# A change to a kernel

A Trainium2 kernel in raw Bass. Each change is traced through the code before it is run; then its result is given, and at the end why.

## The inputs

From the reference program:

~~~python
kernel_name = 'mk_early_fusion_d1_tok_img1024_r4_94a5b7'
~~~

The reference program's inputs, by name, type and shape:

~~~text
x: float32 [64, 3, 96, 96]
txt: float32 [64, 77, 256]
L0_tok_W: float32 [256, 768]
L0_tok_b: float32 [256]
L0_tok_cls_token: float32 [1, 1, 256]
L0_tok_pos_enc: float32 [1, 37, 256]
L0_attn_Wq: float32 [256, 256]
L0_attn_bq: float32 [256]
L0_attn_Wk: float32 [256, 256]
L0_attn_bk: float32 [256]
L0_attn_Wv: float32 [256, 256]
L0_attn_bv: float32 [256]
L0_attn_Wo: float32 [256, 256]
L0_attn_bo: float32 [256]
L0_ffn_gate_w: float32 [8, 256]
L0_ffn_w_gate: float32 [8, 128, 256]
L0_ffn_w_up: float32 [8, 128, 256]
L0_ffn_w_down: float32 [8, 256, 128]
~~~

## The kernel

This version passes the check below. Parts that the changes do not touch are left out, as marked.

~~~python
from contextlib import ExitStack
import numpy as np
import concourse.bass as bass
from concourse import mybir
F32 = mybir.dt.float32
F32R = mybir.dt.float32r
BF16 = mybir.dt.bfloat16
I32 = mybir.dt.int32
U32 = mybir.dt.uint32
ALU = mybir.AluOpType
ACT = mybir.ActivationFunctionType
AX_X = mybir.AxisListType.X
P = 128
IMAGES = 64
PAIRS = IMAGES // 2
PATCHES = 36
# ... lines 17 to 20 left out
D = 256
KC = D // P
FEAT = 768
FC = FEAT // P
# ... lines 25 to 33 left out
QW = 256
PT = IMAGES * PATCHES // P
POS_TILES = 9
SEL_W = P + PATCHES + 1
POS_N, POS_LOW = PATCHES + 3, 64
POS_K = POS_LOW + 48
TILES = (TOKENS + EXPERTS * (P - 1)) // P
NO_TOKEN = 1 << 20
LN_EPS = 1e-5
Z_EPS = 1e-6
CONSTS = {
    "c_ident": (P, P), "c_earlier": (TOK, TOK), "c_mask": (P, KVW), "c_weight8": (TOK, EXPERTS),
    "c_region": (P, 2 * EXPERTS), "c_regcol": (EXPERTS, 1), "c_tri": (EXPERTS, 2 * EXPERTS),
}
CONST_W = sum(w for _, w in CONSTS.values())
SLOT_W = TILES * EXPERTS + TILES
ROW_SETS = [range(0, 1), range(1, 2), range(2, 3), range(3, 4), range(4, 6), *(range(n, min(n + 3, 32)) for n in range(6, 32, 3))]
# ... lines 51 to 56 stand in the diff
        self.n = unroll * m + c
    def __add__(self, k):
        return Turn(self.m, self.c + k, self.unroll)
    def __sub__(self, k):
        return Turn(self.m, self.c - k, self.unroll)
    def had(self, back):
        return not self.fixed or self.n - back >= 0
    def within(self, count):
        return not self.fixed or 0 <= self.n < count
    def upto(self, back=0, per=1):
        return per * (self.n - back + 1)
    def slot(self, ring):
        return self.c % ring
    def rounds(self, ring, back=0):
        return self.m * (self.unroll // ring) + (self.c - back) // ring + 1
def build(nc, x, txt, w_tok, pos, wq, bq, wkgv, wo, wo_rows, bias, bv, bo_col, wgu, wdown, ids, consts, slots, out):
    scratch = nc.dram_tensor("sorted_rows", (EXPERTS * REGION + P, ROW), F32, kind="Internal").ap()
    with ExitStack() as ctx:
        def sb(name, shape, dt=F32, at=ctx):
            return at.enter_context(nc.sbuf_tensor(name, shape, dt))
        def parts(name, shape, at=ctx):
            return sb(name + "_hi", shape, F32R, at), sb(name + "_lo", shape, F32R, at)
        def ps(name, shape):
            return ctx.enter_context(nc.psum_tensor(name, shape, F32))
        def sem(name):
            return ctx.enter_context(nc.semaphore(name))
        rows_all = sb("rows_all", [P, TILES, ROW])
        wq_hi, wq_lo = parts("wq", [P, KC, D])
        wkgv_hi, wkgv_lo = parts("wkgv", [P, KC, KGW + D])
        wo_hi, wo_lo = parts("wo", [P, KC, KGW])
        wgu_hi, wgu_lo = parts("wgu", [P, EXPERTS, KC, 2 * INNER])
# ... lines 88 to 91 left out
        bias_bf = sb("bias_bf", [P, BIAS_W], BF16)
# ... lines 93 to 101 left out
        con, at = {}, 0
# ... lines 103 to 109 left out
        wdown_hi, wdown_lo = parts("wdown", [P, EXPERTS, D])
# ... lines 111 to 116 left out
        spread1 = sb("spread1", [TOK, 8, 2])
        xn = sb("xn", [TOK, 2, D])
        xnT_hi, xnT_lo = parts("xnT", [P, 2, KC, QW])
        held = sb("held", [EXPERTS, 1])
        held_i = sb("held_i", [EXPERTS, 1], I32)
        tiles_i = sb("tiles_i", [EXPERTS, 1], I32)
        tiles_f = sb("tiles_f", [EXPERTS, 1])
        ends = sb("ends", [1, 2 * EXPERTS])
        tail_at = sb("tail_at", [1, EXPERTS], I32)
        past = sb("past", [1, TILES, EXPERTS])
        past_n = sb("past_n", [1, TILES, EXPERTS])
        slot_e = sb("slot_e", [1, TILES])
        slot_s = sb("slot_s", [1, TILES])
        slot_r = sb("slot_r", [1, TILES])
        slot_r2 = sb("slot_r2", [1, TILES])
# ... lines 132 to 138 stand in the diff
            w_tok_hi, w_tok_lo = parts("w_tok", [P, FC, D], room)
            bias_s = sb("bias_s", [BIAS_R, BIAS_W], at=room)
            bo_s = sb("bo_s", [P, KC, BIAS_R], at=room)
            average = sb("average", [P, P], at=room)
        with ExitStack() as room:
            q_exp = sb("q_exp", [P, KC, 2 * TOK], at=room)
            q_relu = sb("q_relu", [P, KC, 2 * TOK], at=room)
            qT = sb("qT", [P, KC, 2 * TOK], at=room)
            k_exp = sb("k_exp", [TOK, 2, D], at=room)
            k_sb = sb("k_sb", [TOK, 2, D], at=room)
            gate_part = sb("gate_part", [TOK, 4, 2, EXPERTS], at=room)
            v_sb = sb("v_sb", [TOK, 2, KC, KVW], at=room)
            kv_sb = sb("kv_sb", [P, 2, KC, KVW], at=room)
            den = sb("den", [TOK, 2, HEADS], at=room)
            z = sb("z", [TOK, 2, HEADS], at=room)
            attn = sb("attn", [TOK, 2, D], at=room)
            attnT_hi, attnT_lo = parts("attnT", [P, KC, 2 * TOK], room)
# ... lines 156 to 166 left out
            first = sb("first", [TOK, 2], at=room)
# ... lines 168 to 173 left out
        with ExitStack() as room:
            xs = sb("xs", [P, 4, D], at=room)
            xsT_hi, xsT_lo = parts("xsT", [P, 4, KC, P], room)
            silu_g = sb("silu_g", [P, 2, INNER], at=room)
            act_u = sb("act_u", [P, 2, INNER], at=room)
            actT_hi, actT_lo = parts("actT", [P, 2, P], room)
# ... lines 180 to 183 left out
        X_UNIT = FC * P
        sizes = [4 * X_UNIT, FC * D, KC * (KGW + D), KC * D, KC * KGW, KC * D]
        starts = [sum(sizes[:n]) for n in range(len(sizes) + 1)]
        assert starts[-1] <= staging.shape[1]
        x_in, w_tok_raw, wkgv_raw, wq_raw, wo_raw, wo_rows_s = (staging[:, a:b] for a, b in zip(starts, starts[1:]))
# ... lines 189 to 200 left out
        gate_mean, wo_gates, bo_gate = b_v[:, 0:EXPERTS], b_v[:, EXPERTS:3 * EXPERTS], b_v[0:BIAS_R, 3 * EXPERTS:4 * EXPERTS]
# ... lines 202 to 206 left out
        def b_tile(banks, t, width, start=0):
            return banks[t.slot(2)][:, start:start + width]
# ... lines 209 to 212 left out
        s_weights = sem("s_weights")
# ... lines 214 to 226 left out
        x_hi_ready = sem("x_hi_ready")
        x_lo_ready = sem("x_lo_ready")
        unit_done = sem("unit_done")
# ... lines 230 to 249 left out
        affine_ready = sem("affine_ready")
        kvm_done = sem("kvm_done")
        kv_ready = sem("kv_ready")
        apply_done = sem("apply_done")
        den_done = sem("den_done")
        z_done = sem("z_done")
        attn_ready = sem("attn_ready")
        turn_attn_done = sem("turn_attn_done")
        attnT_hi_ready = sem("attnT_hi_ready")
        attnT_lo_ready = sem("attnT_lo_ready")
        wo_done = sem("wo_done")
        h2_ready = sem("h2_ready")
        stats2_done = sem("stats2_done")
        mv2_ready = sem("mv2_ready")
        rstd2_step = sem("rstd2_step")
        gate_step = sem("gate_step")
# ... lines 266 to 271 stand in the diff
        top_n_ready = sem("top_n_ready")
        ranked_ready = sem("ranked_ready")
        first_ready = sem("first_ready")
        chosen_ready = sem("chosen_ready")
        so_far_ready = sem("so_far_ready")
        tanh_ready = sem("tanh_ready")
        rank_done = sem("rank_done")
        place_ready = sem("place_ready")
        field_step = sem("field_step")
        scattered = [sem(f"scattered{k}") for k in range(4)]
        down_hi_ready = sem("down_hi_ready")
        down_lo_ready = sem("down_lo_ready")
        table_pe = sem("table_pe")
        table_step = sem("table_step")
        table_ready = sem("table_ready")
        tail_zeroed = sem("tail_zeroed")
        row_loaded = [sem(f"row_loaded{k}") for k in range(4)]
        xs_ready = sem("xs_ready")
        turn_x_done = sem("turn_x_done")
        xsT_hi_ready = sem("xsT_hi_ready")
        xsT_lo_ready = sem("xsT_lo_ready")
        gu_done = sem("gu_done")
        silu_ready = sem("silu_ready")
        act_ready = sem("act_ready")
        turn_a_done = sem("turn_a_done")
        actT_hi_ready = sem("actT_hi_ready")
        actT_lo_ready = sem("actT_lo_ready")
        down_done = sem("down_done")
# ... lines 300 to 306 stand in the diff
        GU_STEP, DOWN_STEP = 18, 26
        EXPERTS_AT = 18
        def ahead(eng, value):
            return value if isinstance(value, int) else eng.to_reg(value)
        def straight(steps, step):
            for i in steps:
                step(Turn(0, i))
        def zero_tails(eng, experts):
            eng.wait_ge(table_ready, 1)
            tail = [eng.alloc_register(f"tail{e}") for e in experts]
            eng.reg_load(tail, tail_at[0:1, experts[0]:experts[-1] + 1])
            for register in tail:
                at = eng.snap(register, min_val=0, max_val=EXPERTS * REGION - P)
                eng.dma_start(scratch[bass.ds(at, P), :], tail_rows[:]).then_inc(tail_zeroed, 16)
        def units(eng, unit, order):
            for what in order:
# ... lines 323 to 330 left out
        def row_pieces(pairs):
            pieces = []
            for image in range(2 * pairs[0], 2 * pairs[-1] + 2):
                first, end = image * PATCHES, (image + 1) * PATCHES
                for t in range(first // P, (end - 1) // P + 1):
                    pieces.append((image, t, max(first, t * P), min(end, (t + 1) * P)))
# ... lines 337 to 344 left out
        def _(sp):
            def load_unit(u):
                k = u.slot(4)
                if u.had(4):
                    sp.wait_ge(x_lo_ready, u.upto(4))
                sp.dma_start(x_in[:, k * X_UNIT:(k + 1) * X_UNIT], x[bass.ds(u.n, 1)]).then_inc(x_loaded[k], 16)
            def load_text(n):
                p = Turn(0, n)
                if p.had(2):
                    sp.wait_ge(mv1_ready, p.upto(2))
                sp.dma_start(rows_all[CLS_AT + 1:TOK, 2 * n:2 * n + 2, 0:D],
                             txt[:, 2 * n:2 * n + 2]).then_inc(s_in[p.slot(2)], 16)
            def patch_rows(k):
                for image, t, first, end in row_pieces(ROW_SETS[k]):
                    at = first - image * PATCHES
                    sp.wait_ge(patches_ready, t + 1)
                    sp.dma_start(rows_all[at:at + end - first, image, 0:D],
                                 patch_out[first - t * P:end - t * P, t]).then_inc(patch_in[k], 16)
            def cls_rows(n):
                half = slice(n * IMAGES // 2, (n + 1) * IMAGES // 2)
# ... lines 365 to 367 left out
            W_HALF = FC // 2 * D
            sp.dma_start(pos_s[:], pos).then_inc(s_pos, 16)
            sp.dma_start(w_tok_raw[:, 0:W_HALF], w_tok[:, 0:W_HALF]).then_inc(s_tokw, 16)
            load_unit(Turn(0, 0))
            sp.dma_start(w_tok_raw[:, W_HALF:], w_tok[:, W_HALF:]).then_inc(s_tokw2, 16)
            load_unit(Turn(0, 1))
            for n in (2, 3):
                load_unit(Turn(0, n))
            sp.dma_start(con_s[:], consts).then_inc(s_const, 16)
            sp.dma_start(ids_s[:], ids).then_inc(s_const, 16)
            sp.dma_start(slots_s[:], slots).then_inc(s_const, 16)
            sp.dma_start(bq_s[:], bq).then_inc(s_small, 16)
            sp.dma_start(bv_s[:], bv).then_inc(s_small, 16)
            load_unit(Turn(0, 4))
            sp.dma_start(wkgv_raw, wkgv).then_inc(s_weights, 16)
            load_unit(Turn(0, 5))
            sp.dma_start(wo_rows_s, wo_rows).then_inc(s_weights, 16)
# ... lines 385 to 391 stand in the diff
            cls_rows(0)
            load_unit(Turn(0, 8))
            load_unit(Turn(0, 9))
            load_unit(Turn(0, 10))
            patch_rows(0)
            load_text(0)
            load_unit(Turn(0, 11))
            patch_rows(1)
            load_text(1)
            load_unit(Turn(0, 12))
            load_unit(Turn(0, 13))
            patch_rows(2)
            load_unit(Turn(0, 14))
            load_unit(Turn(0, 15))
            patch_rows(3)
# ... lines 407 to 415 left out
            sp.wait_ge(x_lo_ready, PT)
# ... lines 417 to 442 left out
            def load_tile(t, again):
                k = t.slot(4)
# ... lines 445 to 457 left out
        def _(pool):
            G = nc.gpsimd
            def rstd1_of(p):
# ... lines 461 to 467 left out
                G.tensor_scalar(ve1[:, 0, :], mv1[:, p % 2, :, 1], LN_EPS, None, ALU.add).then_inc(rstd1_step, 1)
                G.tensor_scalar(ve1[:, 1, :], mv1[:, p % 2, :, 0], -1.0, None, ALU.mult).then_inc(rstd1_step, 1)
                pool.wait_ge(rstd1_step, 5 * p + 2)
                G.tensor_tensor(rstd1[:, k, :], ve1[:, 0, :], half_neg[0:TOK, :], ALU.pow).then_inc(rstd1_step, 1)
                pool.wait_ge(rstd1_step, 5 * p + 3)
                G.tensor_tensor(shift1[:, k, :], ve1[:, 1, :], rstd1[:, k, :], ALU.mult).then_inc(rstd1_step, 1)
                G.tensor_tensor(spread1[:, k, :], ve1[:, 0, :], rstd1[:, k, :], ALU.mult).then_inc(rstd1_step, 1)
            def rstd2_of(p):
# ... lines 476 to 481 left out
                G.tensor_scalar(ve2[:, 0, :], mv2[:, k, :, 1], LN_EPS, None, ALU.add).then_inc(rstd2_step, 1)
                G.tensor_scalar(ve2[:, 1, :], mv2[:, k, :, 0], -1.0, None, ALU.mult).then_inc(rstd2_step, 1)
                pool.wait_ge(rstd2_step, 5 * p + 2)
                G.tensor_tensor(rstd2[:, k, :], ve2[:, 0, :], half_neg[0:TOK, :], ALU.pow).then_inc(rstd2_step, 1)
                pool.wait_ge(rstd2_step, 5 * p + 3)
                G.tensor_tensor(shift2[:, k, :], ve2[:, 1, :], rstd2[:, k, :], ALU.mult).then_inc(rstd2_step, 1)
                pool.wait_ge(rstd1_step, 5 * p + 5)
                G.tensor_tensor(ratio[:], spread1[:, p % 8, :], rstd2[:, k, :], ALU.mult).then_inc(rstd2_step, 1)
            def top_value(p):
# ... lines 491 to 494 left out
                G.tensor_tensor(top_n[:, p % 2, :], top[:, p % 2, :], ratio[:], ALU.mult).then_inc(top_n_ready, 1)
            def count_chosen(p):
# ... lines 497 to 500 left out
                G.tensor_tensor(so_far[0:TOK, (p + 1) % 2], so_far[0:TOK, p % 2], chosen[:, p % 2],
                                ALU.add).then_inc(so_far_ready, 1)
            def scatter(p):
# ... lines 504 to 506 left out
                G.tensor_scalar(route_w[:], tanh_top[:, p % 2, :], 1.0, 0.5, ALU.add, ALU.mult).then_inc(field_step, 1)
                G.tensor_copy(rows[:, k, :, ID].bitcast(I32), ids_s[:, 2 * p:2 * p + 2]).then_inc(field_step, 1)
                pool.wait_ge(field_step, 5 * p + 1)
                G.tensor_tensor(rows[:, k, :, GAIN], route_w[:], rstd2[:, k, :], ALU.mult).then_inc(field_step, 1)
                G.tensor_tensor(rows[:, k, :, SHIFT], route_w[:], shift2[:, k, :], ALU.mult).then_inc(field_step, 1)
                pool.wait_ge(place_ready, p + 1)
                G.tensor_copy(place[:, k, :], place_f[:, k, :]).then_inc(field_step, 1)
                pool.wait_ge(field_step, 5 * p + 5)
                for b in range(2):
                    G.indirect_dma_start(
                        out=scratch[0:EXPERTS * REGION, :],
                        out_offset=bass.IndirectOffsetOnAxis(ap=place[:, k, b:b + 1], axis=0),
                        in_=rows[:, k, b, :], in_offset=None).then_inc(scattered[k], 16)
            def step(i):
                if 0 <= i - 3:
                    rstd2_of(i - 3)
                if 0 <= i - 4:
                    scatter(i - 4)
                if 0 <= i + 2 < PAIRS:
                    rstd1_of(i + 2)
# ... lines 527 to 532 stand in the diff
            pool.wait_ge(s_posb, 2)
            pool.wait_ge(patches_ready, PT)
            for i in range(PAIRS + 1):
                step(i)
            count_chosen(PAIRS - 2)
            rstd2_of(PAIRS - 2)
            top_value(PAIRS - 2)
            scatter(PAIRS - 3)
            rstd2_of(PAIRS - 1)
            count_chosen(PAIRS - 1)
            top_value(PAIRS - 1)
            scatter(PAIRS - 2)
            scatter(PAIRS - 1)
            def tile_step(j):
                if (j - 1).within(TILES):
                    t = j - 1
                    until, until2 = ahead(pool, 16 * t.rounds(4)), ahead(pool, 16 * t.rounds(4, 4))
                    pool.wait_ge(s_prep, 1)
                    pool.wait_ge(row_loaded[t.slot(4)], until)
                    if t.had(4):
                        pool.wait_ge(stored[t.slot(4)], until2)
                    G.tensor_copy(result_id[:, t.slot(4):t.slot(4) + 1],
                                  rows_all[:, bass.ds(t.n, 1), ID].bitcast(I32)).then_inc(id_copied, 1)
                if (j - 2).within(TILES):
                    t = j - 2
                    k = t.slot(4)
                    until = ahead(pool, t.upto())
                    pool.wait_ge(s_prep, 1)
                    pool.wait_ge(id_copied, until)
                    pool.wait_ge(result_ready, until)
                    G.indirect_dma_start(
                        out=out, out_offset=bass.IndirectOffsetOnAxis(ap=result_id[:, k:k + 1], axis=0),
                        in_=result[:, k, :], in_offset=None,
                        bounds_check=TOKENS - 1, oob_is_err=False).then_inc(stored[k], 16)
            straight(STEPS_B, tile_step)
        @block.scalar
        def _(act):
            S = nc.scalar
# ... lines 571 to 579 stand in the diff
                act.wait_ge(s_expert_w, 32 * EXPERTS)
                at = e * (GU + DOWN)
                S.copy(wgu_hi[:, e].rearrange("p k d -> p (k d)"), expert_raw[:, at:at + GU]).then_inc(gu_hi_ready, 1)
            def down_high(n):
                for e in (2 * n, 2 * n + 1):
                    at = e * (GU + DOWN) + GU
                    last = S.copy(wdown_hi[:, e], expert_raw[:, at:at + DOWN])
                last.then_inc(down_hi_ready, 2)
            def attention_high(p):
                act.wait_ge(turn_attn_done, p + 1)
                if p >= 1:
                    act.wait_ge(wo_done, p)
                S.copy(attnT_hi[:], turned()).then_inc(attnT_hi_ready, 1)
            def tanh(p):
                act.wait_ge(top_n_ready, p + 1)
                if p >= 2:
                    act.wait_ge(field_step, 5 * (p - 1))
                S.activation(tanh_top[:, p % 2, :], top_n[:, p % 2, :], ACT.Tanh, scale=0.5).then_inc(tanh_ready, 1)
            def normalised(p):
# ... lines 599 to 601 left out
                for b in range(2):
                    last = S.activation(xn[:, b, :], rows_all[0:TOK, 2 * p + b, 0:D], ACT.Identity,
                                        bias=shift1[:, p % 8, b:b + 1], scale=rstd1[:, p % 8, b:b + 1])
                last.then_inc(xn_ready, 1)
            def keys(p):
# ... lines 607 to 609 left out
                S.copy(gate_part[:, p % 4], b_kg[0:TOK, :, D:KGW]).then_inc(gate_part_ready, 1)
                if p >= 1:
                    act.wait_ge(k_ready, p)
                S.activation(k_exp[:], b_kg[0:TOK, :, 0:D], ACT.Exp, bias=one_neg[0:TOK, :]).then_inc(kv_parts, 1)
            def denominators(p):
# ... lines 615 to 618 left out
                S.activation(den[:].rearrange("p b (k h) -> p b k h", k=KC), heads[:, :, :, P:KVW], ACT.Identity,
                             bias=z_eps[0:TOK, :]).then_inc(den_done, 1)
            def tokens_high(p):
# ... lines 622 to 624 left out
                S.copy(xnT_hi[:, p % 2, :, 0:2 * TOK], turned()).then_inc(xnT_hi_ready, 1)
            def queries(p):
# ... lines 627 to 629 left out
                for c in range(KC):
                    at = b_w[:, c, 0:2 * TOK]
                    S.activation(q_exp[:, c, :], at, ACT.Exp, bias=bq_s[:, c:c + 1])
                    last = S.activation(q_relu[:, c, :], at, ACT.Relu, bias=bq_s[:, c:c + 1])
# ... lines 634 to 651 left out
                if 0 <= i:
                    queries(i)
            def w_tok_part(h, arrived):
                half, at = slice(h * FC // 2, (h + 1) * FC // 2), slice(h * FC // 2 * D, (h + 1) * FC // 2 * D)
                act.wait_ge(arrived, 16)
                S.copy(w_tok_hi[:, half].rearrange("p f d -> p (f d)"), w_tok_raw[:, at]).then_inc(w_hi, 1)
            def positions(n):
                act.wait_ge(pos_done, n + 2)
                S.copy(posb[:, 2 * n:2 * n + 2].rearrange("p t d -> p (t d)"), pos_bank(n)).then_inc(posb_ready, 1)
            def positions_last():
                act.wait_ge(pos_done, 1)
                S.copy(posb[:, POS_TILES - 1], pos_bank(4)[:, 0:D]).then_inc(posb_ready, 1)
                S.copy(cls_row[:], pos_bank(4)[0:1, D:2 * D]).then_inc(posb_ready, 1)
            def weight_high(n):
                act.wait_ge(s_weights, 16 * WEIGHT_DMAS)
# ... lines 667 to 672 stand in the diff
            unit(Turn(0, 1))
            positions_last()
            positions(0)
            unit(Turn(0, 2))
            positions(1)
            positions(2)
            unit(Turn(0, 3))
            positions(3)
            for n in range(4, PT):
                unit(Turn(0, n))
                if 12 <= n < 15:
                    weight_high(n - 12)
            act.wait_ge(s_small, 16 * SMALL_DMAS)
            step(-1)
            for i in range(PAIRS):
# ... lines 688 to 696 left out
            S.activation(silu_ahead[:], bq_s[:, 0:1], ACT.Silu)
            def tile_step(j):
                if j.within(TILES):
                    t = j
                    act.wait_ge(gu_done, t.upto())
                    S.activation(silu_g[:, t.slot(2)], b_tile(b_gu, t, INNER), ACT.Silu).then_inc(silu_ready, 1)
                if (j + 2).within(TILES):
                    t = j + 2
                    act.wait_ge(turn_x_done, t.upto())
                    S.copy(xsT_hi[:, t.slot(4)], b_tile(b_x, t, KC * P).rearrange("p (k t) -> p k t", k=KC)).then_inc(xsT_hi_ready, 1)
                if (j - 1).within(TILES):
                    t = j - 1
                    act.wait_ge(turn_a_done, t.upto())
                    if t.had(2):
                        act.wait_ge(down_done, t.upto(2))
                    S.copy(actT_hi[:, t.slot(2)], b_tile(b_a, t, P)).then_inc(actT_hi_ready, 1)
                if (j + 4).within(TILES):
                    t = j + 4
                    until = ahead(act, t.upto())
                    act.wait_ge(s_small, 16)
                    act.wait_ge(affine_ready, until)
                    S.activation(xs[:, t.slot(4)], rows_all[:, bass.ds(t.n, 1), 0:D], ACT.Identity,
                                 bias=affine[:, t.slot(4), 0:1], scale=affine[:, t.slot(4), 1:2]).then_inc(xs_ready, 1)
            straight(STEPS_B, tile_step)
        @block.vector
        def _(dve):
            V = nc.vector
            def low(to, whole, high):
                return V.tensor_tensor(to, whole, high.bitcast(F32), ALU.subtract)
            V.memset(tail_rows[:, 0:ID], 0.0)
            V.memset(tail_rows[:, ID:].bitcast(I32), NO_TOKEN)
# ... lines 728 to 734 stand in the diff
                half, at = slice(h * FC // 2, (h + 1) * FC // 2), slice(h * FC // 2 * D, (h + 1) * FC // 2 * D)
                dve.wait_ge(w_hi, h + 1)
                low(w_tok_lo[:, half].rearrange("p f d -> p (f d)"), w_tok_raw[:, at],
                    w_tok_hi[:, half].rearrange("p f d -> p (f d)")).then_inc(w_lo, 1)
            def position():
                for k in range(2):
                    V.memset(xnT_hi[:, k, :, 2 * TOK:].bitcast(F32), 0.0)
                    last = V.memset(xnT_lo[:, k, :, 2 * TOK:].bitcast(F32), 0.0)
                last.then_inc(s_posb, 1)
                dve.wait_ge(s_pos, 16)
                V.tensor_copy(pos_r[:], pos_s[:]).then_inc(pos_split, 1)
                dve.wait_ge(pos_split, 1)
                low(pos_r[POS_LOW:, SEL_W:], pos_s[POS_LOW:, SEL_W:], pos_r[POS_LOW:, SEL_W:]).then_inc(pos_split, 1)
            def tables():
                dve.wait_ge(s_const, 16 * CONST_DMAS)
                V.tensor_copy(earlier[:], con["c_earlier"])
                for k in range(2):
                    last = V.tensor_copy(so_far[:, k], con["c_region"].rearrange("p (b e) -> p b e", b=2))
                last.then_inc(s_posb, 1)
            def patches_out(t):
                dve.wait_ge(unit_done, t.upto())
                if t.n < POS_TILES:
                    dve.wait_ge(posb_ready, t.n // 2 + 3 if t.n < POS_TILES - 1 else 1)
                V.tensor_tensor(patch_out[:, t.n], patch_bank(t), posb[:, t.n % POS_TILES], ALU.add).then_inc(patches_ready, 1)
# ... lines 759 to 766 stand in the diff
                for b in range(2):
                    last = V.bn_stats(to[:, b, :], src(b))
                last.then_inc(done, 1)
                dve.wait_ge(done, p + 1)
                for b in range(2):
                    last = V.bn_aggr(mv[:, b, :], to[:, b, :])
                last.then_inc(ready, 1)
            def turned():
                return b_t[:, 0:4 * TOK].rearrange("p (k t) -> p k t", k=KC)
            def stats_1(p):
                for k, pairs in enumerate(ROW_SETS):
                    if p == pairs[0]:
                        dve.wait_ge(patch_in[k], 16 * len(row_pieces(pairs)))
                if p == 0:
                    dve.wait_ge(s_cls_rows, 16)
# ... lines 782 to 787 left out
            def tokens_low(p):
                dve.wait_ge(xnT_hi_ready, p + 1)
                low(xnT_lo[:, p % 2, :, 0:2 * TOK], turned(), xnT_hi[:, p % 2, :, 0:2 * TOK]).then_inc(xnT_lo_ready, 1)
            def attention_low(p):
                dve.wait_ge(attnT_hi_ready, p + 1)
                low(attnT_lo[:], turned(), attnT_hi[:]).then_inc(attnT_lo_ready, 1)
# ... lines 794 to 811 left out
            def values(p):
                dve.wait_ge(kvp_done, p + 1)
                dve.wait_ge(s_small, 16 * SMALL_DMAS)
# ... lines 815 to 853 left out
            def route(p):
# ... lines 855 to 864 left out
                V.tensor_reduce(first[:], ranked[:], AX_X, ALU.max).then_inc(first_ready, 1)
# ... lines 866 to 869 left out
                V.tensor_tensor(chosen[:, p % 2], ranked[:],
                                first[:].rearrange("p (b a) -> p b a", a=1).to_broadcast([TOK, 2, EXPERTS]),
# ... lines 872 to 883 left out
            def gate_up_low(e):
                at = e * (GU + DOWN)
                dve.wait_ge(gu_hi_ready, e + 1)
                low(wgu_lo[:, e].rearrange("p k d -> p (k d)"), expert_raw[:, at:at + GU],
                    wgu_hi[:, e].rearrange("p k d -> p (k d)")).then_inc(gu_lo_ready, 1)
            def down_low(n):
                dve.wait_ge(down_hi_ready, 2 * n + 2)
                for e in (2 * n, 2 * n + 1):
                    at = e * (GU + DOWN) + GU
                    last = low(wdown_lo[:, e], expert_raw[:, at:at + DOWN], wdown_hi[:, e])
# ... lines 894 to 911 left out
                if 0 <= i:
                    keys(i)
                    values(i)
                if 0 <= i - 2:
                    residual(i - 2)
                    gate_logits(i - 2)
                if 0 <= i - 1:
                    attention(i - 1)
                if 0 <= i + 1 < PAIRS:
                    tokens_low(i + 1)
                if 0 <= i - 2:
                    stats_2(i - 2)
            def gate_centred():
                dve.wait_ge(gate_pe, 1)
                V.tensor_tensor(gate_c, gate_c, gate_mean.rearrange("p (k e) -> p k e", k=1).to_broadcast([P, KC, EXPERTS]),
# ... lines 927 to 949 stand in the diff
                low(to[:].rearrange("p k d -> p (k d)"), whole, high[:].rearrange("p k d -> p (k d)")).then_inc(weight_step, 1)
            def room_setup():
                for n in (PT - 2, PT - 1):
                    patches_out(Turn(0, n))
                dve.wait_ge(patches_ready, PT)
                V.memset(v_sb[:, :, :, P:], 1.0)
                V.memset(rows[:, :, :, ID + 1:], 0.0).then_inc(room_ready, 1)
            units(dve, unit, [
                position, lambda: w_tok_part(0), 0, lambda: w_tok_part(1), 1, 2, 3, 4, 5, tables, *range(6, 10),
                gate_centred, 10, 11, gate_columns, 12, lambda: weight_low(0), 13, lambda: weight_low(1), lambda: step(-2), 14,
                lambda: weight_low(2), 15, 16, 17, lambda: step(-1), room_setup])
            for i in range(PAIRS):
                step(i)
            masked(PAIRS - 1)
            places(PAIRS - 4)
# ... lines 965 to 980 left out
            done = [0]
            def link(ins):
                ins.then_inc(table_step, 1)
                done[0] += 1
                dve.wait_ge(table_step, done[0])
            dve.wait_ge(table_pe, 1)
            V.tensor_copy(tail_at[:], region_ends).then_inc(table_ready, 1)
            link(V.tensor_scalar(held[:], region_end, con["c_regcol"][:, 0:1], float(P - 1), ALU.subtract, ALU.add))
# ... lines 989 to 1004 left out
            def tile_step(j):
                if j.within(TILES):
                    t = j
                    dve.wait_ge(silu_ready, t.upto())
                    V.tensor_tensor(act_u[:, t.slot(2)], b_tile(b_gu, t, INNER, INNER), silu_g[:, t.slot(2)],
                                    ALU.mult).then_inc(act_ready, 1)
                if (j + 2).within(TILES):
                    t = j + 2
                    dve.wait_ge(xsT_hi_ready, t.upto())
                    low(xsT_lo[:, t.slot(4)], b_tile(b_x, t, KC * P).rearrange("p (k t) -> p k t", k=KC),
                        xsT_hi[:, t.slot(4)]).then_inc(xsT_lo_ready, 1)
                if (j - 1).within(TILES):
                    t = j - 1
                    dve.wait_ge(actT_hi_ready, t.upto())
                    low(actT_lo[:, t.slot(2)], b_tile(b_a, t, P), actT_hi[:, t.slot(2)]).then_inc(actT_lo_ready, 1)
                if (j - 2).within(TILES):
                    t = j - 2
                    dve.wait_ge(down_done, t.upto())
                    if t.had(4):
                        dve.wait_ge(stored[t.slot(4)], 16 * t.rounds(4, 4))
                    V.tensor_tensor(result[:, t.slot(4)], b_tile(b_y, t, D), rows_all[:, bass.ds(t.n, 1), 0:D],
                                    ALU.add).then_inc(result_ready, 1)
                if (j + 5).within(TILES):
                    t = j + 5
                    until = ahead(dve, 16 * t.rounds(4))
                    dve.wait_ge(s_posb, 2)
                    dve.wait_ge(row_loaded[t.slot(4)], until)
                    V.tensor_copy(affine[:, t.slot(4), :], rows_all[:, bass.ds(t.n, 1), SHIFT:GAIN + 1]).then_inc(affine_ready, 1)
            straight(STEPS_B, tile_step)
        @block.tensor
        def _(pe):
            T = nc.tensor
            def product(to, left, right, start, stop):
                (left_hi, left_lo), (right_hi, right_lo) = left, right
                T.matmul(to, left_hi, right_hi, start=start, stop=False)
# ... lines 1040 to 1046 stand in the diff
                for f in range(FC):
                    if u.fixed and u.n == 0 and f % (FC // 2) == 0:
                        pe.wait_ge(w_lo, f // (FC // 2) + 1)
                    last = product(patch_bank(u), (xp_hi[:, xk, f, :], xp_lo[:, xk, f, :]),
                                   (w_tok_hi[:, f, :], w_tok_lo[:, f, :]), f == 0, f == FC - 1)
                last.then_inc(unit_done, 1)
            def rank(p):
                pe.wait_ge(chosen_ready, p + 1)
                if p >= 1:
                    pe.wait_ge(so_far_ready, p)
                if p < PAIRS - 3:
                    pe.wait_ge(attn_ready, p + 3)
                elif p == PAIRS - 3:
                    pe.wait_ge(v_ready, PAIRS)
                elif p == PAIRS - 2:
                    pe.wait_ge(attnT_lo_ready, PAIRS)
# ... lines 1063 to 1093 left out
            def project(p):
                k_, tokens = p % 2, [slice(b * TOK, (b + 1) * TOK) for b in range(2)]
# ... lines 1096 to 1099 left out
                for b in range(2):
                    to = b_kg[0:TOK, b, 0:KGW]
                    T.matmul(to, ones_bf[:], bias_bf[:, BIAS_K:], start=True, stop=False)
# ... lines 1103 to 1114 left out
            def project_out(p):
# ... lines 1116 to 1119 left out
                for b in range(2):
                    to = b_w[0:TOK, b, 0:KGW]
                    T.matmul(to, ones_bf[:], bias_bf[:, BIAS_O:BIAS_K], start=True, stop=False)
                    for c in range(KC):
                        at = slice(b * TOK, (b + 1) * TOK)
# ... lines 1125 to 1148 left out
            def queries(p):
# ... lines 1150 to 1153 left out
                for c in range(KC):
                    for k in range(KC):
                        w = slice(c * P, (c + 1) * P)
# ... lines 1157 to 1176 left out
            def gate_centre():
                pe.wait_ge(s_prep, 1)
                pe.wait_ge(s_weights, 16 * WEIGHT_DMAS)
# ... lines 1180 to 1183 left out
            def gate_weights():
# ... lines 1185 to 1190 left out
                for k in range(KC):
                    last = T.matmul(bo_gate, bo_s[:, k, :], gate_c[:, k, :], start=(k == 0), stop=(k == KC - 1))
# ... lines 1193 to 1195 left out
                pe.wait_ge(s_posb, 1)
                step(n)
            def position(t, bank, at):
                start = t * P % PATCHES
                return T.matmul(bank[:, at:at + D], pos_r[:, start:start + P], pos_r[:, SEL_W:], start=True, stop=True)
            def positions():
                pe.wait_ge(pos_split, 2)
                position(POS_TILES - 1, pos_bank(4), 0)
                T.matmul(pos_bank(4)[0:1, D:2 * D], pos_r[:, SEL_W - 1:SEL_W], pos_r[:, SEL_W:],
                         start=True, stop=True).then_inc(pos_done, 1)
                for n in range(4):
                    position(2 * n, pos_bank(n), 0)
                    position(2 * n + 1, pos_bank(n), D).then_inc(pos_done, 1)
            positions()
            units(pe, unit, [0, 1, 2, lambda: pe.wait_ge(posb_ready, 2), *range(3, 9), gate_centre, 9, 10, gate_weights,
# ... lines 1211 to 1217 stand in the diff
            rank(PAIRS - 4)
            key_value(PAIRS - 1)
            turn_attention(PAIRS - 2)
            apply(PAIRS - 1)
            project_out(PAIRS - 2)
            rank(PAIRS - 3)
            turn_attention(PAIRS - 1)
            project_out(PAIRS - 1)
            rank(PAIRS - 2)
            rank(PAIRS - 1)
            pe.wait_ge(so_far_ready, PAIRS)
            for b in range(2):
                T.matmul(region_ends, ones_bf[:, 0:1], so_far[:, PAIRS % 2, b, :], start=(b == 0), stop=(b == 1))
            for b in range(2):
                last = T.matmul(region_end, so_far[:, PAIRS % 2, b, :], ones_bf[:, 0:1], start=(b == 0), stop=(b == 1))
# ... lines 1233 to 1243 left out
            def expert(t):
                return pe.snap(expert_of[t.n // EXPERT_LOAD % 2][t.slot(EXPERT_LOAD)], min_val=0, max_val=EXPERTS - 1)
            def tile_step(j):
                g = j.n // EXPERT_LOAD + 1
                if j.slot(EXPERT_LOAD) == 2 and 1 < g < TILES // EXPERT_LOAD:
                    load_experts(g)
                if j.within(TILES):
                    t = j
                    e = expert(t)
                    pe.wait_ge(xsT_lo_ready, t.upto())
                    for k in range(KC):
                        last = product(b_tile(b_gu, t, 2 * INNER), (xsT_hi[:, t.slot(4), k, :], xsT_lo[:, t.slot(4), k, :]),
                                       (wgu_hi[:, bass.ds(e, 1), k, :], wgu_lo[:, bass.ds(e, 1), k, :]), k == 0, k == KC - 1)
                    last.then_inc(gu_done, 1)
                if (j + 2).within(TILES):
                    t = j + 2
                    pe.wait_ge(xs_ready, t.upto())
                    for k in range(KC):
                        last = T.transpose(b_tile(b_x, t, P, k * P), xs[:, t.slot(4), k * P:(k + 1) * P], ident)
                    last.then_inc(turn_x_done, 1)
                if (j - 1).within(TILES):
                    t = j - 1
                    pe.wait_ge(act_ready, t.upto())
                    T.transpose(b_tile(b_a, t, P), act_u[:, t.slot(2)], ident).then_inc(turn_a_done, 1)
                if (j - 2).within(TILES):
                    t = j - 2
                    e = expert(t)
                    pe.wait_ge(actT_lo_ready, t.upto())
                    if t.had(2):
                        pe.wait_ge(result_ready, t.upto(2))
                    product(b_tile(b_y, t, D), (actT_hi[:, t.slot(2)], actT_lo[:, t.slot(2)]),
                            (wdown_hi[:, bass.ds(e, 1), :], wdown_lo[:, bass.ds(e, 1), :]), True, True).then_inc(down_done, 1)
            straight(STEPS_B, tile_step)
def constants():
# ... lines 1278 to 1281 left out
    region = np.zeros((P, 2 * EXPERTS), f)
# ... lines 1283 to 1292 left out
    packed, at = np.zeros((P, CONST_W), f), 0
    for name, (height, width) in CONSTS.items():
        packed[0:height, at:at + width] = tables[name]
        at += width
    return packed
def slot_constants():
    t = np.arange(TILES)
    return np.concatenate([np.repeat(t, EXPERTS), t * P]).astype(np.float32)[None]
def selectors():
    s = np.zeros((POS_N, SEL_W), np.float32)
    c = np.arange(SEL_W - 1)
    s[c % PATCHES, c] = 1.0
    s[PATCHES, c] = 1.0
    s[PATCHES + 1:, SEL_W - 1] = 1.0
    return s
def stacked(a):
    s = np.zeros((POS_K, a.shape[1]), np.float32)
    s[0:POS_N], s[POS_LOW:POS_LOW + POS_N] = a, a
    return s
def biases(bo, bk):
    s = zeros(BIAS_R, BIAS_W)
    for row in BIAS_ROWS:
        s[row, BIAS_O:BIAS_O + D], s[row, BIAS_K:BIAS_K + D] = bo, bk
    s[1, BIAS_K:BIAS_K + D] = 1.0
    return s
def bias_columns(bo):
    s = zeros(P, KC, BIAS_R)
    for row in BIAS_ROWS:
        s[:, :, row] = bo.reshape(KC, P).T
    return s
def zeros(*shape):
    return np.zeros(shape, np.float32)
def token_ids():
    at = np.concatenate([np.arange(1, PATCHES + 1), [0], np.arange(PATCHES + 1, TOK)])
    return (np.arange(IMAGES)[None, :] * TOK + at[:, None]).astype(np.int32)
def kernel(**inputs):
    import numpy as _np
    import concourse.bacc as _bacc
    from concourse import mybir as _mybir
    from concourse.bass_utils import run_bass_kernel_spmd as _run
    v = {k.replace("L0_", ""): _np.asarray(a) for k, a in inputs.items()}
    def chunks(a):
        return a.reshape(-1, P, a.shape[-1]).transpose(1, 0, 2)
    px = 16
    patches = v["x"].reshape(IMAGES, 3, 6, px, 6, px).transpose(0, 2, 4, 1, 3, 5).reshape(PT, P, FC, P)
    layout = {
# ... lines 1339 to 1346 left out
        "wo": chunks(_np.concatenate([v["attn_Wo"].T, zeros(D, EXPERTS)], axis=1)).reshape(P, -1),
        "wo_rows": chunks(v["attn_Wo"]).reshape(P, -1),
        "bias": biases(v["attn_bo"], v["attn_bk"]),
# ... lines 1350 to 1368 left out
~~~

## The check

Each version is built for the chip and then run in the instruction-level simulator with its race detector on. The run must end, and the outputs must be finite and agree with the reference within bounds. A version can fail by a data race, a semaphore race, a deadlock, NaN or inf, wrong values, a read of memory that it has not written, or a refusal by the build. The simulator fills memory that was never written with NaN and refuses most reads of bytes that still belong to an earlier tile.

## Change 1, to the kernel above

~~~diff
--- before.py
+++ after.py
@@ -51,6 +51,7 @@
 KGW = D + EXPERTS
 BIAS_O, BIAS_K, BIAS_W = 0, KGW, 2 * KGW
 BIAS_ROWS, BIAS_R = (0, 32, 64), 80
+X_RING = 3
 class Turn:
     def __init__(self, m, c, unroll=4):
         self.m, self.c, self.unroll, self.fixed = m, c, unroll, isinstance(m, int)
@@ -132,7 +133,7 @@
         slot_row = sb("slot_row", [1, TILES], I32)
         slot_expert = sb("slot_expert", [1, TILES], I32)
         with ExitStack() as room:
-            xp_hi, xp_lo = parts("xp", [P, 2, FC, P], room)
+            xp_hi, xp_lo = parts("xp", [P, X_RING, FC, P], room)
             posb = sb("posb", [P, POS_TILES, D], at=room)
             pos_s = sb("pos_s", [POS_K, SEL_W + D], at=room)
             pos_r = sb("pos_r", [POS_K, SEL_W + D], F32R, room)
@@ -266,6 +267,8 @@
         gate_pe = sem("gate_pe")
         kg_done = sem("kg_done")
         bias_step = sem("bias_step")
+        s_bias = sem("s_bias")
+        bo_gate_ready = sem("bo_gate_ready")
         gate_part_ready = sem("gate_part_ready")
         logits_ready = sem("logits_ready")
         top_ready = sem("top_ready")
@@ -300,7 +303,7 @@
         result_ready = sem("result_ready")
         id_copied = sem("id_copied")
         stored = [sem(f"stored{k}") for k in range(4)]
-        SMALL_DMAS, WEIGHT_DMAS = 2, 6
+        SMALL_DMAS, WEIGHT_DMAS = 2, 5
         CONST_DMAS = 3
         EXPERT_LOAD = 16
         STEPS_B = range(-5, TILES + 3)
@@ -385,7 +388,6 @@
             sp.dma_start(bo_s[:], bo_col).then_inc(s_weights, 16)
             load_unit(Turn(0, 6))
             sp.dma_start(wo_raw, wo).then_inc(s_weights, 16)
-            sp.dma_start(bias_s[:], bias).then_inc(s_weights, 16)
             load_unit(Turn(0, 7))
             sp.dma_start(wq_raw, wq).then_inc(s_weights, 16)
             sp.wait_ge(posb_ready, 6)
@@ -527,6 +529,25 @@
                 if 0 <= i - 3:
                     top_value(i - 3)
                     count_chosen(i - 3)
+            done = [0]
+            def bias_link(ins):
+                ins.then_inc(bias_step, 1)
+                done[0] += 1
+                pool.wait_ge(bias_step, done[0])
+            def bias_parts(columns):
+                for r, first in enumerate(BIAS_ROWS):
+                    below = slice(first, BIAS_R)
+                    whole, part = bias_s[below, columns], bias_bf[below, columns]
+                    bias_link(G.tensor_copy(part, whole))
+                    if r < 2:
+                        rest = slice(BIAS_ROWS[r + 1], BIAS_R)
+                        bias_link(G.tensor_tensor(bias_s[rest, columns], bias_s[rest, columns], bias_bf[rest, columns], ALU.subtract))
+            pool.wait_ge(s_bias, 16)
+            bias_link(G.memset(bias_bf[BIAS_ROWS[2]:], 0.0))
+            bias_parts(slice(BIAS_K, BIAS_W))
+            bias_parts(slice(0, D))
+            pool.wait_ge(bo_gate_ready, 1)
+            bias_parts(slice(D, BIAS_K))
             step(-2)
             step(-1)
             pool.wait_ge(s_const, 16 * CONST_DMAS)
@@ -571,9 +592,9 @@
             def unit(u):
                 k = u.slot(4)
                 act.wait_ge(x_loaded[k], 16 * u.rounds(4))
-                if u.had(2):
-                    act.wait_ge(unit_done, u.upto(2))
-                S.copy(xp_hi[:, u.slot(2)].rearrange("p f n -> p (f n)"), x_in[:, k * X_UNIT:(k + 1) * X_UNIT]).then_inc(x_hi_ready, 1)
+                if u.had(X_RING):
+                    act.wait_ge(unit_done, u.upto(X_RING))
+                S.copy(xp_hi[:, u.slot(X_RING)].rearrange("p f n -> p (f n)"), x_in[:, k * X_UNIT:(k + 1) * X_UNIT]).then_inc(x_hi_ready, 1)
             def turned():
                 return b_t[:, 0:4 * TOK].rearrange("p (k t) -> p k t", k=KC)
             def gate_up_high(e):
@@ -667,6 +688,7 @@
                 act.wait_ge(gate_step, (1, 2, 2)[n])
                 raw, hi = ((wkgv_raw, wkgv_hi), (wq_raw, wq_hi), (wo_raw, wo_hi))[n]
                 S.copy(hi[:].rearrange("p k d -> p (k d)"), raw).then_inc(weight_hi, 1)
+            act.dma_start(bias_s[:], bias).then_inc(s_bias, 16)
             w_tok_part(0, s_tokw)
             unit(Turn(0, 0))
             w_tok_part(1, s_tokw2)
@@ -728,7 +750,6 @@
             V.memset(half_neg[:], -0.5)
             V.memset(one_neg[:], -1.0)
             V.memset(z_eps[:], Z_EPS)
-            V.memset(bias_bf[BIAS_ROWS[2]:], 0.0)
             V.memset(average[:], 1.0 / D)
             V.memset(ones_bf[:], 1.0).then_inc(s_prep, 1)
             def w_tok_part(h):
@@ -759,8 +780,8 @@
             def unit(u):
                 k = u.slot(4)
                 dve.wait_ge(x_hi_ready, u.upto())
-                low(xp_lo[:, u.slot(2)].rearrange("p f n -> p (f n)"), x_in[:, k * X_UNIT:(k + 1) * X_UNIT],
-                    xp_hi[:, u.slot(2)].rearrange("p f n -> p (f n)")).then_inc(x_lo_ready, 1)
+                low(xp_lo[:, u.slot(X_RING)].rearrange("p f n -> p (f n)"), x_in[:, k * X_UNIT:(k + 1) * X_UNIT],
+                    xp_hi[:, u.slot(X_RING)].rearrange("p f n -> p (f n)")).then_inc(x_lo_ready, 1)
                 if u.had(2):
                     patches_out(u - 2)
             def stats(src, to, mv, done, ready, p):
@@ -927,23 +948,9 @@
                                 ALU.subtract).then_inc(gate_step, 1)
             def gate_columns():
                 dve.wait_ge(gate_pe, 2)
+                dve.wait_ge(s_bias, 16)
                 V.tensor_copy(wo_gate, wo_gates.rearrange("p (k e) -> p k e", k=KC)).then_inc(gate_step, 1)
-                V.tensor_copy(bias_s[:, BIAS_O + D:BIAS_K], bo_gate).then_inc(bias_step, 1)
-                dve.wait_ge(bias_step, 1)
-                V.tensor_copy(bias_bf[0:BIAS_R], bias_s[:]).then_inc(bias_step, 1)
-                second, third = slice(BIAS_ROWS[1], BIAS_ROWS[2]), slice(BIAS_ROWS[2], BIAS_R)
-                dve.wait_ge(bias_step, 2)
-                for rows_of in (second, third):
-                    last = V.tensor_tensor(bias_s[rows_of], bias_s[rows_of], bias_bf[rows_of], ALU.subtract)
-                last.then_inc(bias_step, 1)
-                dve.wait_ge(bias_step, 3)
-                for rows_of in (second, third):
-                    last = V.tensor_copy(bias_bf[rows_of], bias_s[rows_of])
-                last.then_inc(bias_step, 1)
-                dve.wait_ge(bias_step, 4)
-                V.tensor_tensor(bias_s[third], bias_s[third], bias_bf[third], ALU.subtract).then_inc(bias_step, 1)
-                dve.wait_ge(bias_step, 5)
-                V.tensor_copy(bias_bf[third], bias_s[third]).then_inc(bias_step, 1)
+                V.tensor_copy(bias_s[:, BIAS_O + D:BIAS_K], bo_gate).then_inc(bo_gate_ready, 1)
             def weight_low(n):
                 whole, high, to = ((wkgv_raw, wkgv_hi, wkgv_lo), (wq_raw, wq_hi, wq_lo), (wo_raw, wo_hi, wo_lo))[n]
                 dve.wait_ge(weight_hi, n + 1)
@@ -1040,7 +1047,7 @@
                 T.matmul(to, left_hi, right_lo, start=False, stop=False)
                 return T.matmul(to, left_lo, right_hi, start=False, stop=stop)
             def unit(u):
-                xk = u.slot(2)
+                xk = u.slot(X_RING)
                 if u.had(4):
                     pe.wait_ge(patches_ready, u.upto(4))
                 pe.wait_ge(x_lo_ready, u.upto())
@@ -1211,7 +1218,7 @@
                              *range(11, 17), lambda: early_step(-1), 17])
             pe.wait_ge(s_posb, 2)
             pe.wait_ge(weight_step, 3)
-            pe.wait_ge(bias_step, 6)
+            pe.wait_ge(bias_step, 16)
             pe.wait_ge(patches_ready, PT)
             for i in range(PAIRS):
                 step(i)
~~~

### Trace

1. The diff, hunk by hunk.
 - A constant `X_RING = 3` is added.
 - `xp_hi`/`xp_lo` go from 2 to 3 slots of `[FC, P]`.
 - Semaphores `s_bias` and `bo_gate_ready` are added.
 - `WEIGHT_DMAS` goes from 6 to 5.
 - The `bias_s` load leaves the sync queue and its `s_weights` increment.
 - Pool gains `bias_link`, `bias_parts`, a memset of `bias_bf[64:]`, and three column passes over `bias_s`/`bias_bf`, counted on `bias_step`.
 - ScalarE `unit` waits `unit_done` three back and uses slot `c % 3`.
 - ScalarE issues the `bias_s` DMA onto `s_bias`.
 - VectorE loses its `bias_bf` memset.
 - VectorE `unit` uses slot `c % 3`.
 - VectorE `gate_columns` keeps `wo_gate` and the `bo_gate` copy, which now increments `bo_gate_ready`; the split goes.
 - PE `unit` uses slot `c % 3`; its final wait becomes `bias_step` 16.

2. Ring of three. Turn 0, 1, 2 use slots 0, 1, 2 with no wait. Turn 3 uses slot 0 and waits `unit_done` for `upto(3)` = 3-3+1 = 1, so unit 0's matmuls are over. Turn 10 uses slot 1 and waits 8, which covers unit 7, also slot 1. Turn 17 uses slot 2 and waits 15, covering unit 14. VectorE writes `xp_lo` only after `x_hi_ready` for the same turn, which inherits that wait. PE reads after `x_lo_ready`. All three engines take the same `c % 3`, and `x_in` keeps its four slots, guarded by `x_lo_ready`. `patches_out(u - 2)` still waits for its own `unit_done`, so the ring is ordered.

3. Could the larger ring deadlock? PE unit 4 needs `patches_ready` 1, and VectorE gives that in unit 2 after `unit_done` 1. ScalarE at unit 3 needs only `unit_done` 1. No cycle arises.

4. Space. The growth is 2 * 6 * 128 * 4 = 6144 bytes in the first room. That room holds 18432 (xp) + 9216 + 1684 + 1684 + 12288 + `bias_s` and small buffers, about 46.5 KB. The rooms' other members and several sizes are left out, so the total cannot be formed.

5. `s_weights` counts. The remaining increments are `wkgv_raw`, `wo_rows_s`, `bo_s`, `wo_raw`, `wq_raw`: five DMAs, 80. `16 * WEIGHT_DMAS` = 80 is reached only when all have landed.

6. `bias_s` load. `act.dma_start(bias_s[:], bias).then_inc(s_bias, 16)` runs on an HWDGE queue with no cast, which is legal. Pool waits `s_bias` 16 before touching it. VectorE also waits 16 before writing columns D to BIAS_K, so the DMA cannot overwrite that result.

7. `bias_step` count. The memset is 1. Each `bias_parts` does copy, subtract, copy, subtract, copy = 5 links. 1 + 3 * 5 = 16 equals the PE wait. Every link is waited on before the next Pool instruction. The Trainium skill's page "GPSIMD Engine Reference" says consecutive Pool instructions are no barrier between its cores; the `pool.wait_ge(bias_step, done[0])` closes that.

8. Value of the split. Rows 0 to 31 hold bf16 of the bias. Rows from 32 are reduced by the first part, then rounded; rows from 64 are reduced twice, then rounded. Only rows 0, 32 and 64 (and the row-1 ones) are filled, as in the removed chain. Rows 80 to 127 are zeroed by Pool's memset before the copies. The numbers are right.

9. Concurrent access with VectorE. Pool's first two passes touch columns BIAS_K to BIAS_W and 0 to D; VectorE writes D to BIAS_K. These are disjoint columns. The third pass waits `bo_gate_ready` 1. PSUM `bo_gate` is read by VectorE only, and PE's `bias_step` 16 wait follows it transitively.

10. Does Pool's wait block others for ever? `bo_gate_ready` needs `gate_pe` 2, which needs weights, `s_prep`, and VectorE's `gate_centred`. None of the printed lines there waits on Pool's `rstd1`. VectorE `step(-2)` comes after `gate_columns`, and Pool `step(-2)` after its release. No cycle appears.

11. Room reuse. `bias_s` begins at about 18432 + 9216 + 3368 + 12288 = 43304 bytes into the room. VectorE's `room_setup` memsets `v_sb` and `rows` without waiting for Pool. `v_sb` follows three `q` buffers of 16 * TOK bytes, with TOK at most 128, plus `k_exp`, `k_sb` and `gate_part`, so it begins near 10 KB and ends far below 43304. Where `rows` lies is in left-out lines. The second room's later PE-fed writes follow `bias_step` 16. The `rows` overlap stays open but looks distant.

12. Operand legality of the Pool instructions. For r = 0, `below` = slice(0, 80): 80 partitions from 0. Then `rest` = slice(32, 80): 48 partitions starting at partition 32, in a `tensor_tensor` on `bias_s` and `bias_bf`. For r = 1, `G.tensor_copy(part, whole)` again covers 32 to 79. For r = 2 the range is 16 partitions from 64. Is 48 partitions from 32 allowed? The span starts in the second quadrant and runs across the 64 boundary into the third. The removed code handled precisely these rows as `second, third = slice(32, 64), slice(64, 80)`, two instructions per step, although one over 32 to 79 would have been shorter and given the same values. Other printed compute slices start at 0 or at 64 (`pos_r[POS_LOW:]`, 48 from 64, `bias_bf[64:]`, 64 from 64), and none starts at 32 and passes 64. The Trainium skill does not say what spans a start partition permits; it describes the 32-partition quadrants only. The usual engine addressing limit is 32 partitions from a start of 32, 64 from 64 and 128 from 0, and the split in the removed lines fits it exactly. Nothing in the new code splits the range, so the access meets the builder as written.

13. Dtypes. fp32 to bf16 `tensor_copy` and an fp32 minus bf16 subtract on Pool are in SBUF, with no PSUM operand. These are ordinary.

14. Weighing. The ring, the counts and the waits hold. The `rows` overlap is possible only on unseen layout. The 48-partition span from partition 32 occurs in six Pool instructions, is certain on every schedule, and would be met at build before any run. The forecast is a refusal by the build; the residual doubt is that the limit is inferred from the removed split and not from a stated rule.

Verdict before the run: the build refuses it (chance of passing: 14 in 100).

### Result

The version was refused by the build.

~~~text
AssertionError: TensorTensor input 0 (bias_s) accesses 48 partitions starting at partition 32; an SBUF/PSUM operand of a non-DMA instruction must start at partition 0 (up to 128 partitions), 64 (up to 64) or 32 or 96 (up to 32)
  line 1373, in kernel: build(nc, out=out, **args)
  line 459, in build: @block.gpsimd
  line 547, in _: bias_parts(slice(BIAS_K, BIAS_W))
  line 544, in bias_parts: bias_link(G.tensor_tensor(bias_s[rest, columns], bias_s[rest, columns], bias_bf[rest, columns], ALU.subtract))
~~~

## Trying a fix

Step 12 found this: the refused TensorTensor on `bias_s` is the r = 0 subtract, whose `rest` holds 80 - 32 = 48 partitions from partition 32, against 32 allowed. The r = 1 copy has the same span. Both need splitting at 64, and PE's count must follow.

~~~diff
--- before.py
+++ after.py
@@ -535,12 +535,15 @@
                 done[0] += 1
                 pool.wait_ge(bias_step, done[0])
+            def bias_spans(first):
+                if first == BIAS_ROWS[1]:
+                    return [slice(BIAS_ROWS[1], BIAS_ROWS[2]), slice(BIAS_ROWS[2], BIAS_R)]
+                return [slice(first, BIAS_R)]
             def bias_parts(columns):
                 for r, first in enumerate(BIAS_ROWS):
-                    below = slice(first, BIAS_R)
-                    whole, part = bias_s[below, columns], bias_bf[below, columns]
-                    bias_link(G.tensor_copy(part, whole))
+                    for below in bias_spans(first):
+                        bias_link(G.tensor_copy(bias_bf[below, columns], bias_s[below, columns]))
                     if r < 2:
-                        rest = slice(BIAS_ROWS[r + 1], BIAS_R)
-                        bias_link(G.tensor_tensor(bias_s[rest, columns], bias_s[rest, columns], bias_bf[rest, columns], ALU.subtract))
+                        for rest in bias_spans(BIAS_ROWS[r + 1]):
+                            bias_link(G.tensor_tensor(bias_s[rest, columns], bias_s[rest, columns], bias_bf[rest, columns], ALU.subtract))
             pool.wait_ge(s_bias, 16)
             bias_link(G.memset(bias_bf[BIAS_ROWS[2]:], 0.0))
@@ -1219,5 +1222,5 @@
             pe.wait_ge(s_posb, 2)
             pe.wait_ge(weight_step, 3)
-            pe.wait_ge(bias_step, 16)
+            pe.wait_ge(bias_step, 22)
             pe.wait_ge(patches_ready, PT)
             for i in range(PAIRS):
~~~

The spans become 0 to 79, 32 to 63 and 64 to 79, all legal. Each `bias_parts` now links 1 + 2 + 2 + 1 + 1 = 7 instructions, so `bias_step` ends at 1 + 3 * 7 = 22, as PE waits. The values stay the same and every link is still awaited. The doubt left is a second fault that the refusal hid: a mixed-dtype rule on Pool, or an ordering fault in left-out lines. Neither looks likely. Chance of passing: 85 in 100.

The patched version passed the check.

The run confirms that the split satisfies the build and that the count of 22 matches; the patched version was not run on a chip. The patch cures the fault for the check and keeps the whole change. It gives up only brevity: six more Pool instructions, each with its own wait. The printed lines show no other place to mend. The run does not test the two split spans apart from each other.

## Why change 1 failed

The rule comes from the message: a non-DMA operand may start at partition 0 (up to 128 partitions), 64 (up to 64), or 32 or 96 (up to 32). Before the change, `gate_columns` took the same rows as two operands, `second, third`, of 32 and 16 partitions, and that split protected them.

On a chip. The build refuses this version, so no program exists and nothing reaches a chip.

The trace in hindsight. The forecast was right. Step 12 decided it: it worked out 48 partitions from 32 and took the limit from the removed `second, third` split. That was an inference, and the message now confirms it for the starts 0, 32 and 64. Its count of six holds: two such instructions in each of three `bias_parts` calls.

Steps 4 and 11 rested on left-out lines, and a build refusal does not settle step 11. The patched version leaves the buffers and `room_setup` as they were and passed with no race reported, so neither the larger ring nor the room's reuse failed the check. The place of `rows` remains unprinted. Step 11 also says that `room_setup` does not wait for Pool. It has no such wait of its own, but it follows VectorE's `step(-1)`, whose `tokens_low(0)` waits for `xnT_hi_ready`. That value derives from `xn`, which reads the `rstd1` that Pool writes in `step(-2)`, after its bias passes. Some of the waits on that path are in left-out lines. The counts of step 7 hold for the version as refused; the split raised them to 7 for each call and 22 in all.

To carry over. When a change merges split row ranges into one computed slice or moves them to another engine, evaluate each slice's start and count. A non-DMA operand in SBUF or PSUM may start only at partition 0 (up to 128 partitions), 64 (up to 64), or 32 or 96 (up to 32).
